# A change to a kernel

A Trainium2 kernel in raw Bass. Each change is traced through the code before it is run; then its result is given, and at the end why.

## The inputs

From the reference program:

~~~python
kernel_name = 'mk_xattn_ffn_d2_seqx_r4_46dfd6'
~~~

The reference program's inputs, by name, type and shape:

~~~text
x: float32 [2, 1024, 256]
ctx_768: float32 [2, 77, 192]
L0_xattn_Wq: float32 [256, 1024]
L0_xattn_Wk: float32 [192, 1024]
L0_xattn_Wv: float32 [192, 1024]
L0_xattn_Wo: float32 [1024, 256]
L0_xattn_bo: float32 [256]
L0_xattn_q_down: float32 [256, 32]
L0_xattn_q_up: float32 [32, 1024]
L0_xattn_q_alpha: float32 [1]
L0_xattn_k_down: float32 [192, 32]
L0_xattn_k_up: float32 [32, 1024]
L0_xattn_k_alpha: float32 [1]
L0_xattn_v_down: float32 [192, 32]
L0_xattn_v_up: float32 [32, 1024]
L0_xattn_v_alpha: float32 [1]
L0_xattn_o_down: float32 [1024, 32]
L0_xattn_o_up: float32 [32, 256]
L0_xattn_o_alpha: float32 [1]
L0_xattn_Wk_ipa: float32 [192, 1024]
L0_xattn_Wv_ipa: float32 [192, 1024]
L0_ffn_Wr1: float32 [256, 64]
L0_ffn_br1: float32 [64]
L0_ffn_Wr2: float32 [64, 8]
L0_ffn_br2: float32 [8]
L0_ffn_Ws1: float32 [256, 1024]
L0_ffn_bs1: float32 [1024]
L0_ffn_Ws2: float32 [1024, 256]
L0_ffn_bs2: float32 [256]
L0_ffn_We1: float32 [8, 256, 1024]
L0_ffn_be1: float32 [8, 1024]
L0_ffn_We2: float32 [8, 1024, 256]
L0_ffn_be2: float32 [8, 256]
L1_xattn_Wq: float32 [256, 256]
L1_xattn_bq: float32 [256]
L1_xattn_Wk: float32 [256, 192]
L1_xattn_bk: float32 [256]
L1_xattn_Wv: float32 [256, 192]
L1_xattn_bv: float32 [256]
L1_xattn_Wo: float32 [256, 256]
L1_xattn_bo: float32 [256]
L1_ffn_router_w: float32 [256, 8]
L1_ffn_w_in: float32 [8, 256, 256]
L1_ffn_b_in: float32 [8, 256]
L1_ffn_w_out: float32 [8, 256, 256]
L1_ffn_b_out: float32 [8, 256]
~~~

## The kernel

This version passes the check below. Parts that the changes do not touch are left out, as marked.

~~~python
# ... lines 1 to 3 stand in the diff
FP = mybir.dt.float32
FR = mybir.dt.float32r
I32 = mybir.dt.int32
ALU = mybir.AluOpType
ACT = mybir.ActivationFunctionType
AX = mybir.AxisListType
P = 128
NB, SEQ, D = 2, 1024, 256
TOK = NB * SEQ
NT = TOK // P
DK = D // P
KEYS, IPA, DC = 77, 4, 192
# ... lines 16 to 21 stand in the diff
LOW = 32
SPLIT = LOW + 1
class Layer:
    def __init__(self, n, heads, dh, segments, lora, hid, shared, func):
        self.n, self.heads, self.dh, self.segments = n, heads, dh, segments
        self.lora, self.hid, self.shared, self.func = lora, hid, shared, func
        self.scale = dh ** -0.5
        self.by_head = len(segments) == 1
        self.hp = P // dh
        self.groups = heads // self.hp
# ... lines 32 to 41 left out
        self.tiles = ROUTED + self.sh_tiles
LAYERS = [
    Layer(0, 16, 64, [(0, KEYS - IPA), (KEYS - IPA, KEYS)], True, 1024, True, ACT.Silu),
    Layer(1, 8, 32, [(0, KEYS)], False, 256, False, ACT.Gelu_apprx_tanh),
]
class Shared:
    pass
def wait(eng, sem, value):
    if not isinstance(value, int) or value > 0:
        eng.wait_ge(sem, value)
# ... lines 52 to 58 left out
class Prepare:
    def __init__(self, nc, g, x, sem):
        self.nc, self.g, self.x = nc, g, x
        self.s_x, self.s_c, self.s_st = sem("prep_x_loaded"), sem("prep_const"), sem("prep_stats")
        self.s_zf = sem("prep_zero_tile")
    def load(self, sp):
# ... lines 65 to 73 stand in the diff
        gp.memset(g.before[:], 1.0).then_inc(self.s_c, 1)
        gp.memset(g.ones[:], 1.0).then_inc(self.s_c, 1)
        pool.wait_ge(self.s_c, 3)
        gp.affine_select(out=g.ident[:], in_=g.ident[:], compare_op=ALU.not_equal, fill=1.0,
                         base=0, pattern=[[-1, P]], channel_multiplier=1).then_inc(self.s_c, 1)
        gp.affine_select(out=g.before[:], in_=g.before[:], compare_op=ALU.is_gt, fill=0.0,
                         base=0, pattern=[[1, P]], channel_multiplier=-1).then_inc(self.s_c, 1)
        gp.iota(g.iota_e[:], pattern=[[0, NT], [1, E]], base=0, channel_multiplier=0,
                allow_small_or_imprecise_dtypes=True).then_inc(self.s_c, 1)
        gp.iota(g.iota_thr[:], pattern=[[0, E], [ST, TOK // ST]], base=0, channel_multiplier=0,
# ... lines 84 to 90 stand in the diff
    def tile_statistics(self, dve, t):
        if t == 0:
            dve.wait_ge(self.s_x, 16)
        self.nc.vector.bn_stats(self.g.stats[:, t, :], self.g.X[:, t, :]).then_inc(self.s_st, 1)
# ... lines 95 to 101 left out
class InverseDeviation:
    def __init__(self, nc, g, sem, tag):
        self.nc, self.g = nc, g
        self.s_v, self.s_q, self.s_r = sem(tag + "_var_eps"), sem(tag + "_sqrt"), sem(tag + "_chain")
# ... lines 106 to 108 left out
    def dve(self, dve):
# ... lines 110 to 114 left out
        v.tensor_tensor(g.sq[:], g.rstd[:], g.rstd[:], ALU.mult).then_inc(s_r, 1)
        dve.wait_ge(s_r, 2)
        v.tensor_tensor(g.sq[:], g.sq[:], g.ve[:], ALU.mult).then_inc(s_r, 1)
        dve.wait_ge(s_r, 3)
        v.tensor_scalar(g.sq[:], g.sq[:], -0.5, 1.5, ALU.mult, ALU.add).then_inc(s_r, 1)
# ... lines 120 to 130 stand in the diff
    s_kv, s_bd = sem(T + "kv"), sem(T + "block_diagonal")
# ... lines 132 to 134 left out
    s_r = sem(T + "rows")
    G, n, hp, dh = L.groups, L.n_g, L.hp, L.dh
    HD = L.heads * dh
    org = KEYS - IPA
    KA = min(DK, 512 // n)
# ... lines 140 to 170 stand in the diff
        ps_u = pb("ps_u", [P, 2, 512])
# ... lines 172 to 174 left out
        base = [sum(L.win[:gi]) for gi in range(G)]
# ... lines 176 to 178 left out
        def first_head(eng):
            keys = L.segments[0][1]
            eng.memset(head0[:, 0:keys], 1.0).then_inc(s_zero, 1)
            eng.memset(head0[:, keys:], 0.0).then_inc(s_zero, 1)
# ... lines 183 to 189 stand in the diff
                    prepare.load(sp)
                if prepare:
                    prepare.zero_slots(sp)
                if before:
                    before.sync(sp)
# ... lines 195 to 201 stand in the diff
                        for k in range(CK):
                            last = nc.tensor.matmul(ps_u[0:RANK, i, 0:NB * KEYS], down[:, k, :], c[:, k], start=k == 0, stop=k == CK - 1)
                        last.then_inc(s_lk, 1)
                def keys_values(gi):
                    wait(pe, s_bd, gi - 1)
# ... lines 207 to 213 stand in the diff
                            parts.append((up[:, gs], low[:, i]))
# ... lines 215 to 224 left out
                for gi in range(G):
                    gs = slice(gi * P, gi * P + P)
                    if L.lora:
                        for r, (up, down) in enumerate(((qu, qd), (od, ou))):
                            wait(pe, s_u_sb, gi * n_u + r - 1)
                            nc.tensor.matmul(ps_u[:, r, 0:D], up[:, gs], down[:], start=True, stop=True).then_inc(s_u, 1)
# ... lines 231 to 237 stand in the diff
                            wait(pe, s_u_sb, gi * n_u + b - 1)
# ... lines 239 to 261 left out
            def _(pool):
                if prepare:
                    prepare.constants(pool)
# ... lines 265 to 280 stand in the diff
                    nc.vector.memset(vbd[:], 0.0).then_inc(s_zero, 1)
                    prepare.ones(dve)
                    dve.wait_ge(s_al, 1)
                    dve.wait_ge(s_lq, 16 * len(loads_lq))
# ... lines 285 to 301 left out
                def add_tile():
                    if added[0] < NT:
                        if before:
                            before.add(dve, added[0])
                        else:
# ... lines 307 to 317 stand in the diff
                            dve.wait_ge(s_u, gi * n_u + r + 1)
                            nc.vector.tensor_tensor(dst[:, gi, :], dst[:, gi, :], ps_u[:, r, 0:D], ALU.add).then_inc(s_u_sb, 1)
                    if gi + 2 < G:
                        block_diagonal(gi + 2)
                    if not L.lora:
                        for b in range(NB):
# ... lines 324 to 327 left out
                            nc.vector.tensor_tensor(g.row[LOW:SPLIT, b, gi * n:(gi + 1) * n], ps_u[0:1, u % 2, 0:n],
                                                    g.row[0:1, b, gi * n:(gi + 1) * n], ALU.subtract).then_inc(s_u_sb, 1)
                    for j, (b, k0) in enumerate(a_items):
                        a = gi * len(a_items) + j
                        dve.wait_ge(s_ahi, a + 1)
# ... lines 333 to 339 stand in the diff
                        deviation.dve(dve)
                for i, (b, ch, nch) in enumerate(b_items):
                    dve.wait_ge(s_bhi, i + 1)
                    nc.vector.tensor_tensor(g.Bl[L.n][:, b, ch:ch + nch, :], ps_b[:, i % 2, 0:nch, :],
# ... lines 344 to 349 stand in the diff
            @block.scalar
            def _(act):
# ... lines 352 to 370 left out
    T = f"at{L.n}_"
    s_xn, s_xt, s_xhi, s_xlo = sem(T + "xn"), sem(T + "x_transposed"), sem(T + "x_high"), sem(T + "x_low")
# ... lines 373 to 375 left out
    s_o, s_res, s_bn, s_pad, s_aggr = sem(T + "out"), sem(T + "residual"), sem(T + "bn"), sem(T + "pad"), sem(T + "aggr")
    H, NS, CH = L.heads, len(L.segments), L.chunks
    with ExitStack() as ctx:
        sb = lambda name, shape, dt=FP: ctx.enter_context(nc.sbuf_tensor(T + name, shape, dt))
        pb = lambda name, shape: ctx.enter_context(nc.psum_tensor(T + name, shape, FP))
        xn = sb("xn", [P, 2, D])
# ... lines 382 to 399 left out
        def steps(eng, body, cuts):
            for lo, hi in cuts:
                if hi - lo < 4:
                    for t in range(lo, hi):
                        body(t, t % 2)
                else:
                    with eng.Fori(lo, hi - 1, 2) as i:
                        body(i, lo % 2)
                        body(i + 1, (lo + 1) % 2)
# ... lines 409 to 551 left out
            def _(pool):
                def step(t, q):
                    wait(pool, s_inv, t + 1)
                    e = pr[:, q, 0:L.cols].rearrange("p (h j) -> p h j", h=H)
                    for i, (j0, j1) in enumerate(L.segments):
                        last = nc.gpsimd.tensor_tensor(e[:, :, j0:j1], e[:, :, j0:j1],
                                                       inv[:, :, i:i + 1].to_broadcast([P, H, j1 - j0]), ALU.mult)
                    last.then_inc(s_pn, 1)
                with pool.Fori(0, NT - 1, 2) as i:
                    step(i, 0)
                    step(i + 1, 1)
def allocate(nc, ctx, sem):
    sb = lambda name, shape, dt=FP: ctx.enter_context(nc.sbuf_tensor(name, shape, dt))
    g = Shared()
    g.X = sb("X", [P, NT, D])
    g.stats, g.mv = sb("stats", [P, NT, 6]), sb("mean_var", [P, NT, 2])
    g.ve, g.sq, g.rstd = sb("var_eps", [P, NT]), sb("deviation", [P, NT]), sb("rstd", [P, NT])
    g.ident, g.before, g.ones = sb("ident", [P, P]), sb("before", [P, P]), sb("ones", [P, P])
# ... lines 570 to 579 stand in the diff
    sb = lambda name, shape: ctx.enter_context(nc.sbuf_tensor(f"{name}{L.n}", shape, FR))
# ... lines 581 to 583 left out
        g.row = sb("row", [P, NB, L.cols])
class Chain:
    def __init__(self, nc, sem, T):
        self.nc, self.sem, self.done = nc, sem(T + "chain"), 0
    def link(self, dve, ins):
        self.done += 1
        ins.then_inc(self.sem, 1)
        dve.wait_ge(self.sem, self.done)
    def prefix(self, dve, bufs, n):
        v, src, to, d = self.nc.vector, bufs[0], 1, 1
# ... lines 594 to 602 left out
    link = lambda ins: chain.link(dve, ins)
# ... lines 604 to 611 left out
        link(v.scalar_tensor_tensor(out=b.tmp[:], in0=b.eq[:], scalar=-float(E), in1=b.far[:], op0=ALU.mult, op1=ALU.add))
# ... lines 613 to 615 left out
    link(v.scalar_tensor_tensor(out=b.pro2[:], in0=b.is1[:], scalar=-4.0, in1=b.pro[:], op0=ALU.mult, op1=ALU.add))
    choose(b.pro2, b.p2, b.i2, b.is2)
class Dense:
    CT = 4
    def __init__(self, nc, ctx, g, L, w, sem):
        self.nc, self.g, self.L, self.w, self.sem = nc, g, L, w, sem
        T = self.T = "d_"
        sb = lambda name, shape, dt=FP: ctx.enter_context(nc.sbuf_tensor(T + name, shape, dt))
# ... lines 624 to 630 left out
        self.ex, self.wt = sb("ex", [P, NT, E]), sb("wt", [P, NT, E])
# ... lines 632 to 635 left out
    def load(self, sp, e):
        q = e % 2
        wait(sp, self.s_w1l, e - 1)
        sp.dma_start(self.w1s[:, q, :], self.w["w1"][e]).then_inc(self.s_w1d[q], 16)
        wait(sp, self.s_w2l, e - 1)
        sp.dma_start(self.w2s[:, q, :], self.w["w2"][e]).then_inc(self.s_w2d[q], 16)
        wait(sp, self.s_h, self.L.m1 * self.NC * (e - 1))
        sp.dma_start(self.b1s[:, q, :], self.w["b1"][e]).then_inc(self.s_b1d[q], 16)
# ... lines 644 to 658 left out
        nc, g, sem, T, CT, NC = self.nc, self.g, self.sem, self.T, self.CT, self.NC
# ... lines 660 to 662 left out
        s_w, s_rh, s_rl = sem(T + "router_loaded"), sem(T + "router_high"), sem(T + "router_low")
        s_xn, s_t = sem(T + "xn"), sem(T + "transposed")
        s_xh, s_xl = sem(T + "x_high"), sem(T + "x_low")
# ... lines 666 to 669 left out
            xn = sb("xn", [P, NT, D])
            rt, rh, rl = sb("router", [P, DK, E]), sb("router_h", [P, DK, E], FR), sb("router_l", [P, DK, E], FR)
# ... lines 672 to 676 left out
                def _(sp):
                    sp.dma_start(rt[:], self.w["r"]).then_inc(s_w, 16)
                    for e in range(2):
                        self.load(sp, e)
                    sp.dma_start(self.b2d[:], self.w["b2d"]).then_inc(self.s_b, 16)
# ... lines 682 to 755 left out
        nc, g, L, sem, T, CT, NC = self.nc, self.g, self.L, self.sem, self.T, self.CT, self.NC
        C, M1 = CT * P, L.m1
        PAIR = 2 * NC
        xh, xl, wt, b2d = self.xh, self.xl, self.wt, self.b2d
        s_m1, s_hh, s_hl, s_m2 = (sem(T + n) for n in ("first", "hidden_high", "hidden_low", "second"))
        s_h = self.s_h
        s_x, s_wt, s_out = (sem(T + n) for n in ("added", "weights", "stored"))
# ... lines 763 to 775 left out
            def steps(eng, body):
                for r in range(PAIR):
                    body(0, r)
                with eng.Fori(1, E // 2 - 1) as i:
                    for r in range(PAIR):
                        body(i, r)
                for r in range(PAIR + 1):
                    body(E // 2 - 1, r)
            with nc.Block() as block:
                @block.sync
                def _(sp):
                    for e in range(2, E):
                        self.load(sp, e)
                    for t in range(NT):
                        sp.wait_ge(s_x, (E - 1) * NT + t + 1)
                        sp.dma_start(out[t * P:(t + 1) * P, :], g.X[:, t, :]).then_inc(s_out, 16)
                    sp.wait_ge(s_out, 16 * NT)
# ... lines 793 to 918 left out
class Route:
    def __init__(self, nc, ctx, g, m, L, w, sem):
        self.nc, self.g, self.m, self.L, self.w, self.sem = nc, g, m, L, w, sem
        T = self.T = f"r{L.n}_"
        sb = lambda name, shape, dt=FP: ctx.enter_context(nc.sbuf_tensor(T + name, shape, dt))
        t8 = lambda name: sb(name, [P, NT, E])
        t1 = lambda name: sb(name, [P, NT, 1])
        self.ex, self.pro, self.pro2, self.eq, self.tmp, self.far = (t8(n) for n in ("ex", "pro", "pro2", "eq", "tmp", "far"))
        self.is1, self.is2, self.both, self.slot = (t8(n) for n in ("is1", "is2", "both", "slot"))
        self.mx, self.sm, self.inv, self.p1, self.p2, self.i1, self.i2, self.ed, self.sf = (
            t1(n) for n in ("mx", "sm", "inv", "p1", "p2", "i1", "i2", "ed", "sf"))
# ... lines 930 to 935 stand in the diff
        self.s_k, self.s_eid = sem(T + "slots"), sem(T + "tile_experts")
    def logits(self):
        nc, g, m, L, w, sem, T = self.nc, self.g, self.m, self.L, self.w, self.sem, self.T
        s_w, s_xn, s_t, s_xt = sem(T + "weights"), sem(T + "xn"), sem(T + "transposed"), [sem(f"{T}x_copied{k}") for k in range(DK)]
        s_r1, s_relu, s_lg = sem(T + "hidden"), sem(T + "relu"), sem(T + "logits")
        deviation = InverseDeviation(nc, g, sem, T + "ln")
        CT, RH = 4, D // 4
        with ExitStack() as ctx:
# ... lines 944 to 953 left out
            with nc.Block() as block:
                @block.sync
# ... lines 956 to 961 stand in the diff
# ... lines 962 to 990 left out
                def _(act):
                    deviation.act(act)
                    nc.scalar.preload_act_table(ACT.Exp)
                    for c in range(chunks + 1):
                        if c < chunks:
                            act.wait_ge(s_t, c + 1)
                            wait(act, s_r1, c - 1)
                            nc.scalar.copy(xt[:, c % 2, 0, :], ps_x[:, c % 2, 0, :]).then_inc(s_xt[0], 1)
                        if c >= 1:
                            act.wait_ge(s_r1, c)
                            wait(act, s_lg, c - 2)
                            nc.scalar.activation(hid[:, 1 - c % 2, :], ps_r[:, 1 - c % 2, :], ACT.Relu, bias=rb1[:, 0:1]).then_inc(s_relu, 1)
                    act.wait_ge(self.chain.sem, 2)
                    nc.scalar.activation(self.ex[:], sh[:], ACT.Exp).then_inc(self.s_ex, 1)
                @block.vector
                def _(dve):
                    v = nc.vector
# ... lines 1008 to 1014 stand in the diff
# ... lines 1015 to 1026 left out
        v, g, link = self.nc.vector, self.g, self.chain.link
# ... lines 1028 to 1037 left out
    def number(self, dve, ps_c):
        v, g, m, c = self.nc.vector, self.g, self.m, self.chain
# ... lines 1040 to 1047 stand in the diff
        link(dve, v.tensor_copy(run[0][:, 1:NT, :], ps_c[:, 1, 0:NT - 1, :]))
# ... lines 1049 to 1053 left out
    def slots(self, dve):
        v, g, m, L, c = self.nc.vector, self.g, self.m, self.L, self.chain
        link, nt_e, start, past, tile_e = c.link, self.nt_e, self.start, self.past, self.tile_e
# ... lines 1057 to 1061 left out
        for i, is_it in enumerate((self.is1, self.is2)):
            link(dve, v.tensor_tensor(self.tmp[:], self.slot[:], is_it[:], ALU.mult))
            link(dve, v.tensor_reduce(self.mx[:], self.tmp[:], AX.X, ALU.add))
            v.tensor_copy(m.slots[:, i, :], self.mx[:, :, 0]).then_inc(self.s_k, 1)
        link(dve, v.tensor_tensor(past[:], ends[0:1, :, :].rearrange("p e a -> p a e").to_broadcast([1, ROUTED, E]),
                                  g.iota_tile[0:1], ALU.is_le))
        link(dve, v.tensor_reduce(tile_e[:], past[:], AX.X, ALU.add))
# ... lines 1069 to 1090 stand in the diff
# ... lines 1091 to 1093 left out
    with ExitStack() as ctx:
        sb = lambda name, shape, dt=FP: ctx.enter_context(nc.sbuf_tensor(T + name, shape, dt))
        pb = lambda name, shape: ctx.enter_context(nc.psum_tensor(T + name, shape, FP))
# ... lines 1097 to 1108 stand in the diff
        ps_c = ps_o[:, 1].rearrange("p a d -> p (a d)")[:, 0:2 * NT * E].rearrange("p (s t e) -> p s t e", s=2, t=NT)
        arrived = lambda j, q: 8 * j + (8 if q else 16)
        first = lambda a, q, k, i: a[:, q, k * L.hid + i * P:k * L.hid + (i + 1) * P]
        second = lambda a, q, i: a[:, q, i * D:(i + 1) * D]
        S = L.sh_tiles
        ROWS = ST // P
        def steps(eng, body, lo, hi, cuts=(3, J - 2)):
            for j in range(lo, cuts[0]):
                body(j, j % 2)
            for c0, c1 in zip(cuts, cuts[1:]):
                if c1 - c0 < 4:
                    for j in range(c0, c1):
                        body(j, j % 2)
                else:
                    with eng.Fori(c0, c1 - 1, 2) as i:
                        body(i, c0 % 2)
                        body(i + 1, 1 - c0 % 2)
            for j in range(cuts[-1], hi):
                body(j, j % 2)
# ... lines 1128 to 1134 left out
            nc.vector.tensor_tensor(w2l[:, q, :], w2s[:, q, :], w2h[:, q, :], ALU.subtract).then_inc(s_w2l, 1)
# ... lines 1136 to 1145 stand in the diff
                    return w[a][bass.ds(e, 1)].rearrange("a p n -> p (a n)")
                def make(shared):
                    def step(j, q):
                        static = isinstance(j, int)
                        if not static or j < J:
# ... lines 1151 to 1166 stand in the diff
# ... lines 1167 to 1170 left out
                make(True)(1, 1)
# ... lines 1172 to 1178 stand in the diff
                    static = isinstance(j, int)
                    if not static or j + 1 < J:
                        wait(pe, s_xl[1 - q], arrived(j + 1, 1 - q))
                        wait(pe, s_xlo, j)
# ... lines 1183 to 1216 left out
            def _(act):
                def make(shared):
                    def step(j, q):
# ... lines 1220 to 1226 left out
                        if not static or 0 <= j < J:
# ... lines 1228 to 1230 left out
                            for mp in range(MP):
# ... lines 1232 to 1237 left out
                                last.then_inc(s_h, 1)
# ... lines 1239 to 1250 stand in the diff
                nc.scalar.preload_act_table(L.func)
                steps(act, make(True), 0, 3, (3,))
# ... lines 1253 to 1260 stand in the diff
                    def step(j, q):
                        static = isinstance(j, int)
# ... lines 1263 to 1268 stand in the diff
                                wait(dve, s_hh, j * MP + mp + 1)
                                nc.vector.tensor_tensor(hl[:, q, MG * mp:MG * (mp + 1), :], hf[:, MG * mp:MG * (mp + 1), :],
                                                        hh[:, q, MG * mp:MG * (mp + 1), :], ALU.subtract).then_inc(s_hl, 1)
                        if not static or 1 <= j <= J:
# ... lines 1273 to 1276 left out
# ... lines 1277 to 1283 stand in the diff
# ... lines 1284 to 1286 left out
                                nc.vector.tensor_tensor(x, x, yo[:, 1 - q], ALU.add).then_inc(s_sx, 1)
# ... lines 1288 to 1291 left out
                        if not static or j + 1 < J:
                            wait(dve, s_m2, j)
                            wait(dve, s_w2d[1 - q], arrived(j + 1, 1 - q))
                            nc.vector.tensor_copy(w2h[:, 1 - q, :], w2s[:, 1 - q, :]).then_inc(s_w2h, 1)
# ... lines 1296 to 1349 stand in the diff
    with ExitStack() as ctx:
        handles = []
        def sem(name):
            handles.append(nc.alloc_semaphore(name=name))
            return handles[-1]
# ... lines 1355 to 1376 stand in the diff
                    dense.prepare()
# ... lines 1378 to 1384 left out
    rows = lambda a, p: c(a.reshape(a.shape[0] // p, p, a.shape[1]).transpose(1, 0, 2))
# ... lines 1386 to 1400 left out
    def experts(p, w1, b1, w2, b2):
        n, _, hid = w1.shape
        out[p + "w1"] = c(w1.reshape(n, DK, P, hid).transpose(0, 2, 1, 3).reshape(n, P, -1))
        out[p + "b1"] = c(b1.reshape(n, hid // P, P).transpose(0, 2, 1))
        out[p + "w2"] = c(w2.reshape(n, hid // P, P, D).transpose(0, 2, 1, 3).reshape(n, P, -1))
        out[p + "b2"] = c(b2)
# ... lines 1407 to 1413 left out
    for row in range(P):
# ... lines 1415 to 1433 left out
~~~

## The check

Each version is built for the chip and then run in the instruction-level simulator with its race detector on. The run must end, and the outputs must be finite and agree with the reference within bounds. A version can fail by a data race, a semaphore race, a deadlock, NaN or inf, wrong values, a read of memory that it has not written, or a refusal by the build. The simulator fills memory that was never written with NaN and refuses most reads of bytes that still belong to an earlier tile.

## Change 1, to the kernel above

~~~diff
--- before.py
+++ after.py
@@ -1,3 +1,4 @@
+import math
 from contextlib import ExitStack
 import concourse.bass as bass
 from concourse import mybir
@@ -16,6 +17,7 @@
 CP, CK = 96, 2
 RANK = 32
 E, TOPK = 8, 2
+TOKEN, GATE, ROW = D, D + 1, D + 2
 ST = 256
 ROUTED = (TOK * TOPK + E * (ST - 1)) // ST
 EPS = 1e-5
@@ -65,9 +67,9 @@
         sp.dma_start(self.g.X[:], self.x.rearrange("(t p) d -> p t d", p=P)).then_inc(self.s_x, 16)
     def zero_slots(self, sp):
         rows = self.g.xs.rearrange("(a p) d -> p a d", p=P)
-        sp.wait_ge(self.s_zf, 1)
+        sp.wait_ge(self.s_zf, 3)
         for a in range(0, rows.shape[1], 2):
-            sp.dma_start(rows[:, a:a + 2, :], self.g.zero[:].rearrange("p (a d) -> p a d", a=2)).then_inc(self.g.s_zeroed, 16)
+            sp.dma_start(rows[:, a:a + 2, :], self.g.zero[:]).then_inc(self.g.s_zeroed, 16)
     def constants(self, pool):
         g, gp = self.g, self.nc.gpsimd
         gp.memset(g.ident[:], 0.0).then_inc(self.s_c, 1)
@@ -84,7 +86,10 @@
                 allow_small_or_imprecise_dtypes=True).then_inc(self.s_c, 1)
         gp.iota(g.iota_tile[:], pattern=[[1, ROUTED], [0, E]], base=0, channel_multiplier=0,
                 allow_small_or_imprecise_dtypes=True).then_inc(self.s_c, 1)
-        gp.memset(g.zero[:], 0.0).then_inc(self.s_zf, 1)
+        gp.memset(g.zero[:, :, 0:D], 0.0).then_inc(self.s_zf, 1)
+        gp.memset(g.zero[:, :, GATE:ROW], 0.0).then_inc(self.s_zf, 1)
+        gp.iota(g.zero[:, :, TOKEN:GATE], pattern=[[0, 2], [1, 1]], base=TOK, channel_multiplier=1,
+                allow_small_or_imprecise_dtypes=True).then_inc(self.s_zf, 1)
     def ones(self, dve):
         dve.wait_ge(self.s_c, 8)
         self.nc.vector.tensor_copy(self.g.ones_r[:], self.g.ones[:]).then_inc(self.s_st, 1)
@@ -120,11 +125,10 @@
         dve.wait_ge(s_r, 4)
         v.tensor_tensor(g.rstd[:], g.rstd[:], g.sq[:], ALU.mult).then_inc(s_r, 1)
         dve.wait_ge(s_r, 5)
-def attention_setup(nc, g, L, w, sem, prepare, before):
+def attention_setup(nc, g, L, w, sem, prepare, before, early):
     T = f"as{L.n}_"
-    s_wq, s_lq = sem(T + "wq_wo_loaded"), sem(T + "low_rank_loaded")
+    s_lq = sem(T + "low_rank_loaded")
     deviation = InverseDeviation(nc, g, sem, T + "ln")
-    s_w, s_wk, s_wv = sem(T + "context_loaded"), sem(T + "wk_loaded"), sem(T + "wv_loaded")
     s_mask = sem(T + "context_masked")
     s_zero, s_al = sem(T + "zeroed"), sem(T + "alpha")
     s_lk, s_lk_sb = sem(T + "ctx_lora"), sem(T + "ctx_lora_copied")
@@ -140,31 +144,31 @@
     with ExitStack() as ctx:
         sb = lambda name, shape, dt=FP: ctx.enter_context(nc.sbuf_tensor(T + name, shape, dt))
         pb = lambda name, shape: ctx.enter_context(nc.psum_tensor(T + name, shape, FP))
-        c = sb("ctx", [CP, CK, NB, KEYS])
-        wk, wv = sb("wk", [CP, CK, HD]), sb("wv", [CP, CK, HD])
-        wq, wo = sb("wq", [P, G, D]), sb("wo", [P, G, D])
-        bo, head0 = sb("bo", [1, D]), sb("head0", [1, P])
-        loads, loads_k, loads_v = [(c, w["ctx"])], [(wk, w["wk"])], [(wv, w["wv"])]
-        loads_q, loads_lq = [(wq, w["wq"]), (wo, w["wo"]), (bo, w["bo"])], []
-        if L.lora:
+        if early:
+            c, wk, wv, wq, wo, bo, bq, bk, bv = (early.tiles[n] for n in ("ctx", "wk", "wv", "wq", "wo", "bo", "bq", "bk", "bv"))
+            s_w, s_wk, s_wv, s_wq = early.s_w, early.s_wk, early.s_wv, early.s_wq
+            n_w, n_wk, n_wv, n_wq = 1, 2, 2, 4
+        else:
+            c = sb("ctx", [CP, CK, NB, KEYS])
+            wk, wv = sb("wk", [CP, CK, HD]), sb("wv", [CP, CK, HD])
+            wq, wo = sb("wq", [P, G, D]), sb("wo", [P, G, D])
+            bo = sb("bo", [1, D])
+            s_w, s_wk, s_wv, s_wq = (sem(T + n) for n in ("context_loaded", "wk_loaded", "wv_loaded", "wq_wo_loaded"))
             ci = sb("ctx_ipa", [CP, CK, NB, KEYS])
-            loads.append((ci, w["ctx"]))
             wki, wvi = sb("wki", [CP, CK, HD]), sb("wvi", [CP, CK, HD])
             kd, vd = sb("kd", [CP, CK, RANK]), sb("vd", [CP, CK, RANK])
             ku, vu = sb("ku", [RANK, HD]), sb("vu", [RANK, HD])
             qu, qd = sb("qu", [RANK, HD]), sb("qd", [RANK, D])
             od, ou = sb("od", [RANK, HD]), sb("ou", [RANK, D])
             al = sb("al", [RANK, 4])
-            loads = [(kd, w["kd"]), (vd, w["vd"]), (al, w["alphas"].to_broadcast([RANK, 4]))] + loads
-            loads_k += [(ku, w["ku"]), (wki, w["wki"])]
-            loads_v += [(vu, w["vu"]), (wvi, w["wvi"])]
+            loads = [(kd, w["kd"]), (vd, w["vd"]), (al, w["alphas"].to_broadcast([RANK, 4])), (c, w["ctx"]), (ci, w["ctx"])]
+            loads_k = [(wk, w["wk"]), (ku, w["ku"]), (wki, w["wki"])]
+            loads_v = [(wv, w["wv"]), (vu, w["vu"]), (wvi, w["wvi"])]
+            loads_q = [(wq, w["wq"]), (wo, w["wo"]), (bo, w["bo"])]
             loads_lq = [(qu, w["qu"]), (qd, w["qd"]), (od, w["od"]), (ou, w["ou"])]
             low = sb("low", [RANK, 2, NB, KEYS])
-        else:
-            bq, bk, bv = sb("bq", [P, G]), sb("bk", [P, G]), sb("bv", [P, G])
-            loads_k.append((bk, w["bk"]))
-            loads_v.append((bv, w["bv"]))
-            loads_q += [(bq, w["bq"])]
+            n_w, n_wk, n_wv, n_wq = len(loads), len(loads_k), len(loads_v), len(loads_q)
+        head0 = sb("head0", [1, P])
         kbd = sb("kbd", [P, G, NB, n])
         vbd = sb("vbd", [P, NB, sum(L.win)])
         ps_kv = pb("ps_kv", [P, 2, 2, 256])
@@ -183,7 +187,8 @@
         with nc.Block() as block:
             @block.sync
             def _(sp):
-                for group, loaded in ((loads, s_w), (loads_k, s_wk), (loads_v, s_wv), (loads_lq, s_lq), (loads_q, s_wq)):
+                groups = () if early else ((loads, s_w), (loads_k, s_wk), (loads_v, s_wv), (loads_lq, s_lq), (loads_q, s_wq))
+                for group, loaded in groups:
                     for dst, src in group:
                         sp.dma_start(dst[:], src).then_inc(loaded, 16)
                 if prepare:
@@ -195,7 +200,7 @@
             n_u = 2
             @block.tensor
             def _(pe):
-                pe.wait_ge(s_w, 16 * len(loads))
+                pe.wait_ge(s_w, 16 * n_w)
                 if L.lora:
                     pe.wait_ge(s_mask, 2)
                     for i, down in enumerate((kd, vd)):
@@ -207,7 +212,7 @@
                     for i, (main, ipa, up) in enumerate(((wk, wki, ku), (wv, wvi, vu)) if L.lora else ((wk, 0, 0), (wv, 0, 0))):
                         gs = slice(gi * P, gi * P + P)
                         if gi == 0:
-                            pe.wait_ge((s_wk, s_wv)[i], 16 * len((loads_k, loads_v)[i]))
+                            pe.wait_ge((s_wk, s_wv)[i], 16 * (n_wk, n_wv)[i])
                         parts = [(main[:, k, gs], c[:, k]) for k in range(CK)]
                         if L.lora:
                             parts += [(ipa[:, k, gs], ci[:, k]) for k in range(CK)]
@@ -231,7 +236,7 @@
                     if gi + 2 < G:
                         keys_values(gi + 2)
                     if gi == 0:
-                        pe.wait_ge(s_wq, 16 * len(loads_q))
+                        pe.wait_ge(s_wq, 16 * n_wq)
                     pe.wait_ge(s_bd, gi + 1)
                     if not L.lora:
                         for b in range(NB):
@@ -265,16 +270,16 @@
                 if L.lora:
                     nc.gpsimd.memset(kbd[:], 0.0).then_inc(s_zero, 1)
                     first_head(nc.gpsimd)
-                if before:
-                    before.gather(pool)
+                if early:
+                    for zeros in (vbd[:], g.row[:].bitcast(FP)):
+                        nc.gpsimd.memset(zeros, 0.0).then_inc(s_zero, 1)
             @block.vector
             def _(dve):
                 if not L.lora:
                     first_head(nc.vector)
-                    for zeros in (kbd[:], vbd[:], g.row[:].bitcast(FP)):
-                        nc.vector.memset(zeros, 0.0).then_inc(s_zero, 1)
+                    nc.vector.memset(kbd[:], 0.0).then_inc(s_zero, 1)
                 if L.lora:
-                    dve.wait_ge(s_w, 16 * len(loads))
+                    dve.wait_ge(s_w, 16 * n_w)
                     nc.vector.memset(c[:, :, :, org:], 0.0).then_inc(s_mask, 1)
                     nc.vector.memset(ci[:, :, :, 0:org], 0.0).then_inc(s_mask, 1)
                     nc.vector.tensor_scalar(al[:], al[:], 1.0 / RANK, None, ALU.mult).then_inc(s_al, 1)
@@ -307,11 +312,11 @@
                             prepare.tile_statistics(dve, added[0])
                         added[0] += 1
                 if not L.lora:
-                    dve.wait_ge(s_wk, 16 * len(loads_k))
-                    dve.wait_ge(s_wv, 16 * len(loads_v))
+                    dve.wait_ge(s_wk, 16 * n_wk)
+                    dve.wait_ge(s_wv, 16 * n_wv)
                 block_diagonal(0)
                 block_diagonal(1)
-                dve.wait_ge(s_wq, 16 * len(loads_q))
+                dve.wait_ge(s_wq, 16 * n_wq)
                 for gi in range(G):
                     if L.lora:
                         for r, dst in enumerate((wq, wo)):
@@ -333,7 +338,7 @@
                         at = (slice(None), b, slice(k0, k0 + KA), slice(gi * n, (gi + 1) * n))
                         nc.vector.tensor_tensor(g.Al[L.n][at], half_a(a), g.Ah[L.n][at], ALU.subtract).then_inc(s_alo, 1)
                         for _ in range(KA):
-                            if before or gi > 0:
+                            if gi > 0:
                                 add_tile()
                     if prepare and gi == G - 2:
                         prepare.statistics(dve)
@@ -344,6 +349,8 @@
                                             g.Bh[L.n][:, b, ch:ch + nch, :], ALU.subtract).then_inc(s_blo, 1)
                     for _ in range(nch):
                         add_tile()
+                while added[0] < NT:
+                    add_tile()
                 if before:
                     before.statistics(dve)
                     deviation.dve(dve)
@@ -570,10 +577,10 @@
     g.ones_r = sb("ones_r", [P, P], FR)
     g.iota_e, g.iota_thr = sb("iota_e", [P, NT, E]), sb("iota_thr", [P, E, TOK // ST])
     g.s_zeroed = sem("slots_zeroed")
-    g.zero = sb("zero", [P, 2 * D])
+    g.zero = sb("zero", [P, 2, ROW])
     g.iota_tile = sb("iota_tile", [P, ROUTED, E])
-    g.xs = nc.dram_tensor("slots_in", [ROUTED * ST, D], FP, kind="Internal").ap()
-    g.ys = nc.dram_tensor("slots_out", [ROUTED * ST, D], FP, kind="Internal").ap()
+    g.xs = nc.dram_tensor("slots_in", [ROUTED * ST, ROW], FP, kind="Internal").ap()
+    g.acc = nc.dram_tensor("accumulated", [TOK + P, D], FP, kind="Internal").ap()
     g.Ah, g.Al, g.Bh, g.Bl = {}, {}, {}, {}
     return g
 def attention_operands(nc, ctx, g, L):
@@ -930,6 +937,7 @@
         self.n_e, self.nt_e, self.ends_a, self.ends_b = (sb(n, [P, E, 1]) for n in ("n_e", "nt_e", "ends_a", "ends_b"))
         self.start, self.over = sb("start", [P, 1, E]), sb("over", [P, E, TOK // ST])
         self.past, self.tile_e = sb("past", [1, ROUTED, E]), sb("tile_e", [1, ROUTED, 1])
+        self.gates = sb("gates", [P, TOPK, NT])
         self.chain = Chain(nc, sem, T)
         self.s_ex, self.s_cnt, self.s_ct = sem(T + "exp"), sem(T + "choices"), sem(T + "counted")
         self.s_sf, self.s_ed, self.s_num = sem(T + "gate_difference"), sem(T + "gate_exp"), sem(T + "numbered")
@@ -956,6 +964,10 @@
                 def _(sp):
                     for dst, src in loads:
                         sp.dma_start(dst[:], src).then_inc(s_w, 16)
+                @block.gpsimd
+                def _(pool):
+                    nc.gpsimd.iota(m.xn[:, :, TOKEN:GATE], pattern=[[P, NT], [1, 1]], base=0, channel_multiplier=1,
+                                   allow_small_or_imprecise_dtypes=True)
                 @block.tensor
                 def _(pe):
                     def transpose(c):
@@ -1008,7 +1020,7 @@
                     deviation.dve(dve)
                     def normalise(c):
                         for t in range(c * CT, (c + 1) * CT):
-                            v.tensor_scalar(m.xn[:, t, :], g.X[:, t, :], g.mv[:, t, 0:1], g.rstd[:, t:t + 1],
+                            v.tensor_scalar(m.xn[:, t, 0:D], g.X[:, t, :], g.mv[:, t, 0:1], g.rstd[:, t:t + 1],
                                             ALU.subtract, ALU.mult).then_inc(s_xn, 1)
                     normalise(0)
                     normalise(1)
@@ -1040,8 +1052,9 @@
         link = c.link
         dve.wait_ge(self.s_ed, 1)
         link(dve, v.tensor_scalar(self.sf[:], self.ed[:], 1.0, None, ALU.add))
-        link(dve, v.reciprocal(m.wt[:, 0, :], self.sf[:, :, 0]))
-        link(dve, v.tensor_tensor(m.wt[:, 1, :], m.wt[:, 0, :], self.ed[:, :, 0], ALU.mult))
+        link(dve, v.reciprocal(self.gates[:, 0, :], self.sf[:, :, 0]))
+        link(dve, v.tensor_tensor(self.gates[:, 1, :], self.gates[:, 0, :], self.ed[:, :, 0], ALU.mult))
+        link(dve, v.tensor_copy(m.xn[:, :, GATE], self.gates[:, 0, :]))
         dve.wait_ge(self.s_ct, 1)
         run = (self.pro2, self.eq, self.tmp)
         link(dve, v.memset(run[0][:, 0, :], 0.0))
@@ -1069,22 +1082,29 @@
         link(dve, v.tensor_scalar(tile_e[:], tile_e[:], float(E - 1), None, ALU.min))
         v.tensor_copy(m.eid[:, L.sh_tiles:L.tiles], tile_e[:, :, 0]).then_inc(self.s_eid, 1)
         dve.wait_ge(self.s_eid, 1)
-def scatter(nc, g, m, pool):
+def scatter(nc, g, m, router, pool, s_gate):
     pool.wait_ge(g.s_zeroed, 16 * ROUTED * ST // P // 2)
-    for t in range(NT):
-        for i in range(TOPK):
+    for i in range(TOPK):
+        pool.wait_ge(router.s_k, i + 1)
+        if i:
+            pool.wait_ge(m.s_sc, 16 * NT * i)
+            nc.gpsimd.tensor_copy(m.xn[:, :, GATE], router.gates[:, i, :]).then_inc(s_gate, 1)
+            pool.wait_ge(s_gate, i)
+        for t in range(NT):
             nc.gpsimd.indirect_dma_start(
                 out=g.xs, out_offset=bass.IndirectOffsetOnAxis(ap=m.slots[:, i, t:t + 1], axis=0),
                 in_=m.xn[:, t, :], in_offset=None).then_inc(m.s_sc, 16)
-def experts(nc, g, m, L, w, sem, router, idle):
+def experts(nc, g, m, L, w, sem, router, idle, early):
     T = f"e{L.n}_"
     s_w1d, s_w2d, s_xl = ([sem(f"{T}{n}_loaded{q}") for q in range(2)] for n in ("w1", "w2", "x"))
     s_b1, s_b2 = sem(T + "b1_loaded"), sem(T + "b2_loaded")
-    s_st = [sem(f"{T}stored{q}") for q in range(2)]
+    s_st = m.s_st = [sem(f"{T}stored{q}") for q in range(2)]
     s_w1h, s_w1l, s_w2h, s_w2l = sem(T + "w1_high"), sem(T + "w1_low"), sem(T + "w2_high"), sem(T + "w2_low")
     s_tr, s_xh, s_xlo = sem(T + "x_transposed"), sem(T + "x_high"), sem(T + "x_low")
     s_m1, s_h, s_hh, s_hl = sem(T + "first"), sem(T + "hidden"), sem(T + "hidden_high"), sem(T + "hidden_low")
     s_m2, s_ev, s_sx = sem(T + "second"), sem(T + "evacuated"), sem(T + "shared_added")
+    s_acc, s_ys, s_gate = sem(T + "shared_stored"), sem(T + "scaled"), sem(T + "second_gates")
+    yo, token, gate = m.yo, m.token, m.gate
     M1, J = L.m1, L.tiles
     MG = 2 if M1 > 2 else 1
     MP = M1 // MG
@@ -1097,12 +1117,11 @@
         w1s, w2s = sb("w1s", [P, 2, W1]), sb("w2s", [P, 2, W1])
         w1h, w1l = sb("w1h", [P, 2, W1], FR), sb("w1l", [P, 2, W1], FR)
         w2h, w2l = sb("w2h", [P, 2, W1], FR), sb("w2l", [P, 2, W1], FR)
-        xin = sb("xin", [P, 2, ST // P, D])
+        xin = sb("xin", [P, 2, ST // P, ROW])
         xh, xl = sb("xh", [P, 2, DK, ST], FR), sb("xl", [P, 2, DK, ST], FR)
         hf = sb("hf", [P, M1, ST])
         hh, hl = sb("hh", [P, 2, M1, ST], FR), sb("hl", [P, 2, M1, ST], FR)
         b1s, b2s = sb("b1s", [P, NE, M1]), sb("b2s", [P, NE, D])
-        yo = sb("yo", [P, 2, ST // P, D])
         ps_x = pb("ps_x", [P, 2, DK, ST])
         ps_h = pb("ps_h", [P, 4, 2, ST])
         ps_o = pb("ps_o", [P, 2, ST // P, D])
@@ -1136,10 +1155,18 @@
         with nc.Block() as block:
             @block.gpsimd
             def _(pool):
-                pool.wait_ge(router.s_k, TOPK)
-                scatter(nc, g, m, pool)
+                scatter(nc, g, m, router, pool, s_gate)
                 for h in idle:
                     pool.sem_clear(h)
+                pool.wait_ge(s_acc, 16 * S)
+                for n in range(ROUTED):
+                    pool.wait_ge(s_ys, n + 1)
+                    if n:
+                        pool.wait_ge(s_st[1 - n % 2], ROWS * arrived(n - 1, 1 - n % 2))
+                    for a in range(ROWS):
+                        nc.gpsimd.indirect_dma_start(
+                            out=g.acc, out_offset=bass.IndirectOffsetOnAxis(ap=token[:, n, a:a + 1], axis=0),
+                            in_=yo[:, n % 2, a, :], in_offset=None, compute_op=ALU.add).then_inc(s_st[n % 2], 16)
             @block.sync
             def _(sp):
                 def of(a, e):
@@ -1151,16 +1178,16 @@
                             e = expert(sp, j)
                             wait(sp, s_w1l, j - 1)
                             sp.dma_start(w1s[:, q, :], of("w1", e)).then_inc(s_w1d[q], 16)
-                            wait(sp, s_tr, j - 1)
+                            wait(sp, s_xlo, j - 1)
                             if shared:
                                 t = j * ROWS
-                                rows = m.xn[:, t:t + ROWS, :] if static else m.xn[:, bass.ds(t, ROWS), :]
+                                rows = m.xn[:, t:t + ROWS, 0:D] if static else m.xn[:, bass.ds(t, ROWS), 0:D]
                             else:
                                 if static and j == S:
                                     sp.wait_ge(m.s_sc, 16 * NT * TOPK)
                                 rows = g.xs.rearrange("(j a p) d -> j p a d", p=P, a=ROWS)
                                 rows = rows[j - S] if static else rows[bass.ds(j - S, 1)].rearrange("j p a d -> p (j a) d")
-                            sp.dma_start(xin[:, q], rows).then_inc(s_xl[q], 16)
+                            sp.dma_start(xin[:, q, :, 0:D] if shared else xin[:, q], rows).then_inc(s_xl[q], 16)
                         if not static or 1 <= j <= J:
                             e = expert(sp, j - 1)
                             wait(sp, s_w2l, j - 2)
@@ -1172,7 +1199,9 @@
                 sp.dma_start(b2s[:], w["b2"].rearrange("(a e) d -> a e d", a=1).to_broadcast([P, NE, D])).then_inc(s_b2, 16)
                 steps(sp, make(True), 2, S, (3, S - 1))
                 sp.wait_ge(router.s_eid, 1)
-                steps(sp, make(False), S, J + 1, (S + 1, J - 2))
+                make(False)(S, S % 2)
+                early.load(sp)
+                steps(sp, make(False), S + 1, J + 1, (S + 1, J - 2))
             @block.tensor
             def _(pe):
                 def step(j, q):
@@ -1239,12 +1268,22 @@
                                 wait(act, s_h, j * MP + mp + 1)
                                 wait(act, s_m2, j - 1)
                                 nc.scalar.copy(hh[:, q, MG * mp:MG * (mp + 1), :], hf[:, MG * mp:MG * (mp + 1), :]).then_inc(s_hh, 1)
-                        if not shared and (not static or j - 2 >= S):
+                        if shared and not static or static and 0 <= j - 2 < S:
+                            wait(act, s_sx, j - 1)
+                            rows = g.acc[0:TOK].rearrange("(j a p) d -> j p a d", p=P, a=ROWS)
+                            t = (j - 2) * ROWS
+                            if static:
+                                act.dma_start(rows[j - 2], g.X[:, t:t + ROWS, :]).then_inc(s_acc, 16)
+                            else:
+                                act.dma_start(rows[bass.ds(j - 2, 1)].rearrange("j p a d -> p (j a) d"),
+                                              g.X[:, bass.ds(t, ROWS), :]).then_inc(s_acc, 16)
+                        elif not static or j - 2 >= S:
                             wait(act, s_ev, j - 1)
-                            rows = g.ys.rearrange("(j a p) d -> j p a d", p=P, a=ROWS)
                             n = j - 2 - S
-                            rows = rows[n] if static else rows[bass.ds(n, 1)].rearrange("j p a d -> p (j a) d")
-                            act.dma_start(rows, yo[:, q]).then_inc(s_st[q], 16)
+                            for a in range(ROWS):
+                                last = nc.scalar.activation(yo[:, q, a, :], yo[:, q, a, :], ACT.Copy,
+                                                            scale=gate[:, n, a:a + 1] if static else gate[:, bass.ds(n, 1), a:a + 1])
+                            last.then_inc(s_ys, 1)
                     return step
                 make(True)(-1, 1)
                 router.gate(act)
@@ -1253,8 +1292,6 @@
                 act.wait_ge(router.s_eid, 1)
                 steps(act, make(True), 3, S + 1, (3, S + 1))
                 steps(act, make(False), S + 1, J + 2, (S + 3, J - 2))
-                for n in (ROUTED - 2, ROUTED - 1):
-                    act.wait_ge(s_st[n % 2], arrived(n, n % 2))
             @block.vector
             def _(dve):
                 def make(shared):
@@ -1263,6 +1300,11 @@
                         if not static or j + 1 < J:
                             low_w1(dve, j + 1, 1 - q)
                             wait(dve, s_xh, j + 2)
+                            if not shared or static and j + 1 >= S:
+                                n = j + 1 - S
+                                for dst, col in ((token, TOKEN), (gate, GATE)):
+                                    nc.vector.tensor_copy(dst[:, n, :] if static else dst[:, bass.ds(n, 1), :].rearrange("p n a -> p (n a)"),
+                                                          xin[:, 1 - q, :, col])
                             nc.vector.tensor_tensor(xl[:, 1 - q], ps_x[:, 1 - q], xh[:, 1 - q], ALU.subtract).then_inc(s_xlo, 1)
                         if not static or 0 <= j < J:
                             for mp in range(MP):
@@ -1277,7 +1319,7 @@
                             n = j - 3 - S
                             if not static or n >= 0:
                                 if not shared:
-                                    wait(dve, s_st[1 - q], arrived(n, 1 - q))
+                                    wait(dve, s_st[1 - q], ROWS * arrived(n, 1 - q))
                             nc.vector.tensor_tensor(yo[:, 1 - q], ps_o[:, 1 - q], b2s[:, bass.ds(e, 1), :].to_broadcast([P, ST // P, D]),
                                                     ALU.add).then_inc(s_ev, 1)
                             if shared:
@@ -1296,54 +1338,64 @@
                             low_w2(dve, j + 1, 1 - q)
                     return step
                 router.choose(dve)
-                steps(dve, make(True), -1, S + 1, (3, S + 1))
+                steps(dve, make(True), -1, S + 1, (3, S - 1))
                 steps(dve, make(False), S + 1, J + 1, (S + 3, J - 2))
-class Combine:
-    NBUF = 4
-    def __init__(self, nc, ctx, g, m, L, sem, out):
-        self.nc, self.g, self.m, self.L, self.out = nc, g, m, L, out
-        T = f"c{L.n}_"
-        self.s_g = [sem(f"{T}gathered{q}") for q in range(self.NBUF)]
-        self.s_f, self.s_x, self.s_bn, self.s_out = sem(T + "used"), sem(T + "x"), sem(T + "bn"), sem(T + "stored")
-        self.y = ctx.enter_context(nc.sbuf_tensor(T + "y", [P, self.NBUF, TOPK, D], FP))
-    def gather(self, pool):
-        for t in range(NT):
-            wait(pool, self.s_f, t + 1 - self.NBUF)
-            for i in range(TOPK):
-                self.nc.gpsimd.indirect_dma_start(
-                    out=self.y[:, t % self.NBUF, i, :], out_offset=None, in_=self.g.ys,
-                    in_offset=bass.IndirectOffsetOnAxis(ap=self.m.slots[:, i, t:t + 1], axis=0)).then_inc(self.s_g[t % self.NBUF], 16)
+class Reload:
+    PARTS = 4
+    def __init__(self, nc, g, m, L, sem):
+        self.nc, self.g, self.m = nc, g, m
+        T = f"l{L.n}_"
+        self.s_x = [sem(f"{T}x_loaded{i}") for i in range(self.PARTS)]
+        self.s_bn = sem(T + "bn")
     def sync(self, sp):
-        if self.out is not None:
-            for t in range(NT):
-                sp.wait_ge(self.s_f, t + 1)
-                sp.dma_start(self.out[t * P:(t + 1) * P, :], self.g.X[:, t, :]).then_inc(self.s_out, 16)
-            sp.wait_ge(self.s_out, 16 * NT)
+        for n in (ROUTED - 2, ROUTED - 1):
+            sp.wait_ge(self.m.s_st[n % 2], 16 * ST // P * (n // 2 + 1))
+        rows = self.g.acc[0:TOK].rearrange("(t p) d -> p t d", p=P)
+        each = NT // self.PARTS
+        for i, s in enumerate(self.s_x):
+            ts = slice(i * each, (i + 1) * each)
+            sp.dma_start(self.g.X[:, ts, :], rows[:, ts, :]).then_inc(s, 16)
     def add(self, dve, t):
-        v, q = self.nc.vector, t % self.NBUF
-        dve.wait_ge(self.s_g[q], 16 * TOPK * (t // self.NBUF + 1))
-        x = self.g.X[:, t, :]
-        for i in range(TOPK):
-            done, n = (self.s_f, t + 1) if i == TOPK - 1 else (self.s_x, t + 1)
-            v.scalar_tensor_tensor(out=x, in0=self.y[:, q, i, :], scalar=self.m.wt[:, i, t:t + 1],
-                                   in1=x, op0=ALU.mult, op1=ALU.add).then_inc(done, 1)
-            dve.wait_ge(done, n)
-        if self.out is None:
-            v.bn_stats(self.g.stats[:, t, :], x).then_inc(self.s_bn, 1)
+        each = NT // self.PARTS
+        if t % each == 0:
+            dve.wait_ge(self.s_x[t // each], 16)
+        self.nc.vector.bn_stats(self.g.stats[:, t, :], self.g.X[:, t, :]).then_inc(self.s_bn, 1)
     def statistics(self, dve):
         dve.wait_ge(self.s_bn, NT)
         for t in range(NT):
             last = self.nc.vector.bn_aggr(self.g.mv[:, t, :], self.g.stats[:, t, :])
         last.then_inc(self.s_bn, 1)
         dve.wait_ge(self.s_bn, NT + 1)
-def mixture(nc, g, m, L, w, sem, handles):
+class Early:
+    def __init__(self, space, w):
+        HD = LAYERS[1].heads * LAYERS[1].dh
+        G = LAYERS[1].groups
+        shapes = {"ctx": [CP, CK, NB, KEYS], "wk": [CP, CK, HD], "wv": [CP, CK, HD], "wq": [P, G, D], "wo": [P, G, D],
+                  "bo": [1, D], "bq": [P, G], "bk": [P, G], "bv": [P, G]}
+        self.w, self.tiles, at = w, {}, 0
+        for name, shape in shapes.items():
+            n = math.prod(shape[1:])
+            flat = space[0:shape[0], at:at + n]
+            dims = [f"d{i}" for i in range(len(shape) - 1)]
+            sizes = {d: size for d, size in zip(dims[1:], shape[2:])}
+            self.tiles[name] = flat.rearrange(f"p ({' '.join(dims)}) -> p {' '.join(dims)}", **sizes)
+            at += n
+    def semaphores(self, sem):
+        self.s_w, self.s_wk, self.s_wv, self.s_wq = (sem("early_" + n) for n in ("ctx", "wk", "wv", "wq_wo"))
+    def load(self, sp):
+        for names, loaded in ((("ctx",), self.s_w), (("wk", "bk"), self.s_wk), (("wv", "bv"), self.s_wv),
+                              (("wq", "wo", "bo", "bq"), self.s_wq)):
+            for name in names:
+                sp.dma_start(self.tiles[name][:], self.w[name]).then_inc(loaded, 16)
+def mixture(nc, g, m, L, w, sem, handles, early):
     with ExitStack() as ctx:
-        m.xn = ctx.enter_context(nc.sbuf_tensor(f"m{L.n}_xn", [P, NT, D], FP))
+        m.xn = m.space[:].rearrange("p (t d) -> p t d", t=NT)
         idle = [h for h in handles if h is not g.s_zeroed]
+        early.semaphores(sem)
         router = Route(nc, ctx, g, m, L, w, sem)
         router.logits()
         m.s_sc = sem(f"m{L.n}_scattered")
-        experts(nc, g, m, L, w, sem, router, idle)
+        experts(nc, g, m, L, w, sem, router, idle, early)
         for h in idle:
             nc.release_semaphore(h)
 def build(nc, t, out):
@@ -1355,22 +1407,25 @@
         g = allocate(nc, ctx, sem)
         ms = []
         for L in LAYERS:
-            sb = lambda name, shape, dt=FP: ctx.enter_context(nc.sbuf_tensor(f"m{L.n}_{name}", shape, dt))
-            m = Shared()
-            m.wt, m.slots = sb("weights", [P, TOPK, NT]), sb("slots", [P, TOPK, NT], I32)
-            m.eid = sb("tile_expert", [1, L.tiles + 1], I32)
-            ms.append(m)
+            ms.append(Shared())
         part = lambda p: {k[len(p):]: a for k, a in t.items() if k.startswith(p)}
+        weights = lambda L: {**part(f"a{L.n}_"), "ctx": t["ctx"]}
         for L, m in zip(LAYERS, ms):
             with ExitStack() as attn:
                 attention_operands(nc, attn, g, L)
-                with ExitStack() as extra:
+                if True:
                     prepare = Prepare(nc, g, t["x"], sem) if L.n == 0 else None
-                    before = Combine(nc, extra, g, ms[L.n - 1], LAYERS[L.n - 1], sem, None) if L.n else None
-                    attention_setup(nc, g, L, {**part(f"a{L.n}_"), "ctx": t["ctx"]}, sem, prepare, before)
+                    before = Reload(nc, g, ms[L.n - 1], L, sem) if L.n else None
+                    attention_setup(nc, g, L, weights(L), sem, prepare, before, early if L.n else None)
                 attention(nc, g, L, sem)
             if L.shared:
-                mixture(nc, g, m, L, part(f"m{L.n}_"), sem, handles)
+                sb = lambda name, shape, dt=FP: ctx.enter_context(nc.sbuf_tensor(f"m{L.n}_{name}", shape, dt))
+                m.slots, m.eid = sb("slots", [P, TOPK, NT], I32), sb("tile_expert", [1, L.tiles + 1], I32)
+                m.token, m.gate = sb("token", [P, ROUTED, ST // P], I32), sb("gate", [P, ROUTED, ST // P])
+                m.space = sb("xn", [P, NT * ROW])
+                m.yo = sb("yo", [P, 2, ST // P, D])
+                early = Early(m.space, weights(LAYERS[1]))
+                mixture(nc, g, m, L, part(f"m{L.n}_"), sem, handles, early)
             else:
                 with ExitStack() as last:
                     dense = Dense(nc, last, g, L, part(f"m{L.n}_"), sem)
~~~

### Trace

1. Diff in order.
- `TOKEN, GATE, ROW = 256, 257, 258`.
- `g.zero` becomes [P,2,ROW]; `s_zf` goes to 3; pad token is TOK+p, pad gate 0.
- `attention_setup` takes `early`: its tiles are views of `m.space` with four `early_` semaphores; vbd and `g.row` memsets move to gpsimd; `add_tile` is gated by `gi > 0`, with a closing `while`.
- `g.xs` rows widen to 258; `g.ys` is replaced by `g.acc` [TOK+P, D] in DRAM.
- `Route` adds `gates`, an iota into `m.xn[..., TOKEN]`, and a gate column.
- `scatter` runs in two passes with `s_gate`.
- `experts`: pool issues accumulating scatters into `g.acc` (`s_acc`, `s_ys`, `s_st`); sp waits on `s_xlo`; act stores shared rows and scales `yo`; dve extracts `token` and `gate`.
- `Combine` becomes `Reload`; `Early` is new; `xn` (now `m.space`) and `yo` move to the outer context.

2. Zero rows. Three gpsimd instructions each add 1 to `s_zf`, and sp waits for 3. The columns 0:256, 256 and 257 cover all 258. ROUTED = (4096+2040)//256 = 23, so 46 row blocks make 23 DMAs, and `16 * ROUTED * ST // P // 2` = 368 = 16·23. Closed.

3. Row contents. The iota gives 128t+p, the token's row. Its column is disjoint from normalise's 0:D and from GATE. It carries no increment; its first reader is the scatter from the same engine in a later Block. The builder's Block exit is not printed, so this stays only a possibility.

4. Two-pass scatter. For i=0, `s_k >= 1` follows the GATE copy, which is linked earlier on dve. For i=1, pool waits `s_sc` 16·16·1 = 256, so all first-pass reads of GATE have ended; it then copies `gates[:,1]` and waits `s_gate` 1. sp's shared loads read only 0:D. No overlap.

5. Does sp free `xin` correctly? For load j, `wait(sp, s_xlo, j - 1)` means tiles 0..j-2 have finished xl. The token and gate copies stand before xl on dve, which the Trainium skill's VectorE queue rule makes strict FIFO. Slot q last held j-2. Closed.

6. dve trips, S=8, J=31. make(True) covers -1..2, Fori 3..6, then 7 and 8 statically. At j=7, n=0 is extracted; at j=8, n=1. make(False) starts at j=9 with n=2. No routed tile is skipped, and the loop body at j=6 reaches only tile 7.

7. act trips. j=2 stores shared tile 0 after `s_sx` 1; Fori 3..8 stores tiles 1..6; j=9 stores tile 7 after `s_sx` 8. That gives 8 increments, 16·8, which pool awaits. j=10 scales n=0 after `s_ev` 9, that is tiles 0..8. The last, j=32, scales n=22. `yo[:, q]` parity equals n%2 since S is even. The activation's scale is a per-partition [P,1] operand, which ScalarE takes.

8. yo reuse. dve at j=11 overwrites tile n=0's slot and waits `ROWS * arrived(0, 0)` = 32 = two DMAs of 16. n=1: 2·(8+8) = 32. n=2: 2·(16+16) = 64. Counts match, and pool at n waits for n-1's full count on the other semaphore. Tiles are therefore serialised, and no cycle appears: after the `s_acc` wait, n's scatter needs only n-1's full count and `s_ys` n+1.

9. Early overlay of `m.space`. Sizes in floats: 308 + 512·2 + 512·2 + 256 + 6 = 2618 of 4128. The load follows sp's j=8 step, which waited `s_sc` 512 (all scatters read) and `s_xlo` 7 (tiles 0..6 loaded). Tile 7 may still be reading `m.xn[:, 14:16]`, but that starts at 14·258 = 3612 > 2618. Closed by the offset.

10. Early counts: 1, 2, 2, 4 tiles against `n_w, n_wk, n_wv, n_wq`. `s_zero` still totals 5, now from two engines; its waits are left out. `idle` is computed before `early.semaphores(sem)`, so those are not cleared.

11. Reload. The waits for n=21 and 22 are 32·11 = 352 and 32·12 = 384, the final totals. bn_stats waits per quarter; the `while` completes 16 tiles before `statistics`. Removing act's final `s_st` waits is covered here, and `yo` lives in the outer context.

12. Space: about 20 KiB now remains through the dense phase, whose sizes are partly left out. No total can be formed.

13. Who writes `g.acc` before the accumulates read it? The Trainium skill's DMA page says an accumulating DMA reads its destination and writes it later. The only plain writes are act's, through `g.acc[0:TOK]`. Rows TOK..TOK+127 are named by every pad slot: `base=TOK, channel_multiplier=1`, copied through xin to `token`. Do pads occur? Slots number 5888, real ones 4096, so 1792 pads always exist. `g.acc` is a new name, so every use is in the diff, and none initialises those rows. The first tile holding a pad therefore adds 0·value to DRAM never written, which is NaN-filled. The rows are never read by `Reload` (`g.acc[0:TOK]`), so no output carries it, but the read itself occurs.

14. Are a tile's two scatters ordered? Inside `for a in range(ROWS)` there is no wait. Real tokens are distinct within one expert tile. Pads use TOK+p for both a=0 and a=1. At most 8 tiles are partial; if every tile is in use, 1792 pads over 8 tiles give some tile at least 224 > 128, so both halves name a common row, and an unused tile names all of them twice. The same page says a write landing between an accumulate's read and write is lost. This is an unordered pair on dump rows; the addend is 0, so values survive. The passing scatter also leaves its DMAs unordered, but to distinct rows.

15. Weighing. The unwritten read in step 13 is certain on any routing and comes with the first pad, at or before the first colliding pair of step 14. Both touch only dump rows, so a check that ignored them would let the version pass. The forecast is a read of never-written DRAM rows, with the race on the same rows as second candidate.

Verdict before the run: it reads memory that it has not written, or goes out of bounds (chance of passing: 40 in 100).

### Result

The version failed with a data race.

~~~text
RaceCondition: Single-core race (core 0)
READ(accumulated) without proper synchronization with prior op WRITE(accumulated) that updates e0_stored1 to 16, but this READ only waited on e0_stored1 >= 0. Both are SDMA packets (numbered per (queue, engine) ring, over the whole run, in the order their producers registered them): prior is packet #34 on SWDGE queue 0 (qPoolDynamic) engine 9; current is packet #35 on SWDGE queue 0 (qPoolDynamic) engine 9: same ring (engine 9), but no packet from #34 up to (not including) #35 carries DMB, and a bit on the later packet itself orders nothing before it. Remedy: DMB on the earlier packet (or one b [cut]
Prior Instruction I-2278 :  PL DMACopy out=[dt.float32@accumulated_set:[[256, 2176], [1, 256]]] in=[dt.float32@m0_yo_set+512:[[1024, 128], [1, 256]], dt.int32@m0_token_set+2:[[46, 128], [1, 1]], R[Pool_last_index_2276]] queue=qPoolDynamic mode=Copy oob_is_err=True cce_op=AluOpType.add single_packet=False ant_dge_precooked=False  update:S[e0_stored1]+=16
Current Instruction I-2281 :  PL DMACopy out=[dt.float32@accumulated_set:[[256, 2176], [1, 256]]] in=[dt.float32@m0_yo_set+768:[[1024, 128], [1, 256]], dt.int32@m0_token_set+3:[[46, 128], [1, 1]], R[Pool_last_index_2279]] queue=qPoolDynamic mode=Copy oob_is_err=True cce_op=AluOpType.add single_packet=False ant_dge_precooked=False  update:S[e0_stored1]+=16
~~~

## Trying a fix

Step 14 found it: I-2278 and I-2281 are tile n=1's halves (token+2, token+3), and the second waited on e0_stored1 >= 0 where 16 is needed. Pads share dump rows. A wait inside the loop orders the halves; step 13's unwritten rows need zeroing too.

~~~diff
--- before.py
+++ after.py
@@ -71,4 +71,5 @@
         for a in range(0, rows.shape[1], 2):
             sp.dma_start(rows[:, a:a + 2, :], self.g.zero[:]).then_inc(self.g.s_zeroed, 16)
+        sp.dma_start(self.g.acc[TOK:TOK + P, :], self.g.zero[:, 0, 0:D]).then_inc(self.g.s_zeroed, 16)
     def constants(self, pool):
         g, gp = self.g, self.nc.gpsimd
@@ -1084,5 +1085,5 @@
         dve.wait_ge(self.s_eid, 1)
 def scatter(nc, g, m, router, pool, s_gate):
-    pool.wait_ge(g.s_zeroed, 16 * ROUTED * ST // P // 2)
+    pool.wait_ge(g.s_zeroed, 16 * (ROUTED * ST // P // 2 + 1))
     for i in range(TOPK):
         pool.wait_ge(router.s_k, i + 1)
@@ -1165,4 +1166,6 @@
                         pool.wait_ge(s_st[1 - n % 2], ROWS * arrived(n - 1, 1 - n % 2))
                     for a in range(ROWS):
+                        if a:
+                            pool.wait_ge(s_st[n % 2], 16 * (ROWS * (n // 2) + a))
                         nc.gpsimd.indirect_dma_start(
                             out=g.acc, out_offset=bass.IndirectOffsetOnAxis(ap=token[:, n, a:a + 1], axis=0),
~~~

Before half 1 of tile n, the semaphore must reach 32·(n//2)+16, exactly the earlier tiles of that parity plus half 0; n=1 gives 16. Totals 352 and 384 stay. Zeroing raises s_zeroed from 368 to 384, and scatter awaits all of it. No space is added. A left-out wait on s_zeroed, or a later fault in the reload or layer 1 that this stop hid, remains the main risk. Chance of passing: 75 in 100.

The patched version passed the check.

The run confirms that the patched version passes; it was not run on a chip. The wait in the `a` loop cures the reported race and gives up the overlap of a tile's two accumulates. Pad rows distinct for `a` = 0 and 1 would be another place to mend. "step 13's unwritten rows need zeroing too" is unproven: no message reports that read, and the zeroing was not tested alone.

## Why change 1 failed

The deciding rule, stated by the Trainium skill's DMA page and seen in the message's READ of `accumulated`, is that an accumulate reads its destination and writes it later. Within one ring, a later packet's read is not ordered after an earlier packet's write, so where two accumulates share rows the kernel's code orders them by a wait on the full completion count; the message also names a bit, DMB, on the earlier packet.

Before the change no DMA accumulated. The scatters were plain writes to distinct slot rows, and `Combine.add` did the sums on dve, with a wait after each.

On a chip an addition could be lost, but on this reading only in rows `g.acc[0:TOK]` never reaches, with gate 0. By the printed code only the checker objects; not run.

The trace in hindsight. Step 14 found the reported pair and its arithmetic holds (1792/8 = 224, above 128). The error is in the ranking: steps 13 and 15 put the unwritten read above it, and the verdict named that read. They took the check's "a read of memory that it has not written" to cover an accumulate's own read of DRAM, which nothing printed settles.

The run reported the race and no unwritten read. The patched version zeroes the rows and adds the wait in one patch, so its pass does not show that the zeroing was needed. The missing wait between the two halves fits a listed failure and also breaks a skill rule, which made it the firmer forecast.

Step 8's "Tiles are therefore serialised" holds; it speaks of tiles, and the reported pair lies inside one. The recounted 2618 floats, 352, 384 and 368 all hold for the failing version.

To carry over. When several accumulating DMAs go to one DRAM tensor and may name the same rows, check that each waits for the previous one's full semaphore count, padding rows included, even inside one tile. An unordered pair on shared rows is a race though the added values are zero and never read.
